# A change to a kernel

A Trainium2 kernel in raw Bass. Each change is traced through the code before it is run; then its result is given, and at the end why.

## The inputs

The reference program's inputs, by name, type and shape:

~~~text
L0_attn_hidden_states: float32 [4, 1024, 128]
L0_attn_W_in: float32 [512, 128]
L0_attn_W_out: float32 [128, 256]
L0_attn_conv_w_fwd: float32 [256, 4]
L0_attn_conv_b_fwd: float32 [256]
L0_attn_Wx_fwd: float32 [96, 256]
L0_attn_Wdt_fwd: float32 [256, 64]
L0_attn_bdt_fwd: float32 [256]
L0_attn_A_log_fwd: float32 [256, 16]
L0_attn_D_fwd: float32 [256]
L0_attn_conv_w_rev: float32 [256, 4]
L0_attn_conv_b_rev: float32 [256]
L0_attn_Wx_rev: float32 [96, 256]
L0_attn_Wdt_rev: float32 [256, 64]
L0_attn_bdt_rev: float32 [256]
L0_attn_A_log_rev: float32 [256, 16]
L0_attn_D_rev: float32 [256]
L0_ffn_weight: float32 [128, 128]
L0_ffn_ln_gamma: float32 [128]
L0_ffn_ln_beta: float32 [128]
~~~

## The kernel

This version passes the check below. Parts that the changes do not touch are left out, as marked.

~~~python
import concourse.bass as bass
from concourse import mybir
from contextlib import ExitStack
BATCH, SEQ, MODEL = 4, 1024, 128
INNER, STATES, TAPS, RANK = 256, 16, 4, 64
P = 128
DT = INNER // P
CHUNK = 512
CHUNKS = SEQ // CHUNK
TT = CHUNK // P
TILES = BATCH * SEQ // P
FWD, REV = 0, 1
GROUPS = ((FWD, 0), (FWD, 1), (REV, 1), (REV, 0))
NG = len(GROUPS)
RING = 4
QUAD, BLOCK = 4, 32
# ... lines 17 to 30 stand in the diff
              (2, 4, 6, 8, 10, 14, 15, 16, 18, 20, 22, 25, 26, 28, 30, 32),
# ... lines 32 to 39 stand in the diff
TOKENS_TAKEN = (10, 0)
# ... lines 41 to 49 stand in the diff
LN1_EPS, LN2_EPS, QUANT_EPS, QB = 1e-5, 1e-3, 1e-5, 128.0
ROUND = 1.5 * 2.0 ** 23
EXP, SILU, SOFTPLUS = "exp_and_others", "silu_and_others", "softplus"
# ... lines 53 to 56 left out
def quad_of(s, n):
    return STATE_QUADS[s][half_of(n)][place_of(n)]
def by_token(s, n):
    return quad_of(s, n) in TOKEN_QUADS[s]
# ... lines 61 to 63 left out
def token_half(b, s, n, e):
    return len(TOKEN_HALVES) * b + TOKEN_HALVES.index((s, n, e))
# ... lines 66 to 69 left out
def turned(b, s, k):
    return token_half(b, s, max(n for n in TOKEN_UNITS[s] if quad_of(s, n) == k), 1) + 1
def products(b, s, k, f=2):
    with_quad = [i for i in range(NG) if k in TOKEN_QUADS[i]]
    return 2 * QUAD * (2 * (len(with_quad) * b + sum(i < s for i in with_quad)) + (f if s in with_quad else 0))
def last_with(b, s, k):
    for i in range(s, s - NG - 1, -1):
        if k in TOKEN_QUADS[i % NG]:
# ... lines 78 to 102 left out
def build(nc, h, w_in, w_out, conv_w_f, conv_b_f, wx_f, wdt_f, bdt_f, alog_f, d_f,
# ... lines 104 to 111 left out
    with ExitStack() as ctx:
        def sb(name, shape, dt=f32):
            return ctx.enter_context(nc.sbuf_tensor(name, shape, dt))
        def pb(name, shape):
            return ctx.enter_context(nc.psum_tensor(name, shape, f32))
        def sem(name):
            return ctx.enter_context(nc.semaphore(name))
        ident = sb("ident", [P, P])
        stack = sb("stack", [P, BLOCK])
        select = sb("select", [P, STATES // QUAD, P])
        w_z_t = sb("w_z_t", [P, INNER])
        w_conv = sb("w_conv", [P, 2, TAPS, INNER])
        w_mix_t = sb("w_mix_t", [P, 4, P])
        wx_rev_t = sb("wx_rev_t", [P, DT, P])
        wdt_t = sb("wdt_t", [P, 2, DT, P])
# ... lines 127 to 129 left out
        bdt = sb("bdt", [P, 2, DT])
        d_col = sb("d_col", [P, 2, DT])
        a_log = sb("a_log", [P, 2, DT, STATES])
        state_of = sb("state_of", [P, QUAD])
        neg_a = sb("neg_a", [P, DT, QUAD, 2, STATES // QUAD])
        gamma_col = sb("gamma_col", [P, 1])
        beta_col = sb("beta_col", [P, 1])
# ... lines 137 to 143 stand in the diff
        xs = sb("xs", [P, 2, DT, CHUNK])
# ... lines 145 to 151 stand in the diff
        b_rep, c_rep = bc_rep[:, :, :, 0, :], bc_rep[:, :, :, 1, :]
        dbx = sb("dbx", [P, DBX_RING, DT, CHUNK])
        hs = sb("hs", [P, RING, DT, CHUNK])
# ... lines 155 to 166 stand in the diff
        neg_mean = sb("neg_mean", [P, TT])
# ... lines 168 to 174 stand in the diff
        w_in_raw = ch[:, 0, :, :].rearrange("p a t -> p (a t)")[:, 0:4 * P].rearrange("p (q m) -> p q m", q=4)
        w_out_raw = ch[:, 1, 0, 0:INNER]
        wx_raw = ch[:, 1, 1, :].rearrange("p (g e) -> p g e", g=2)
        wdt_raw = ch[:, 2, 0, :].rearrange("p (g a r) -> p g a r", g=2, a=DT)
        spread = resid
        a_rows = xn[:, 0:2, :].rearrange("p t m -> p (t m)").rearrange("p (k i) -> p k i", i=QUAD)
# ... lines 181 to 191 left out
        xn_rows = nc.dram_tensor("xn_rows", (P, (BATCH - 1) * SEQ), f32).ap()
        bc_rows = nc.dram_tensor("bc_rows", (NG, STATES, 2, CHUNK), f32).ap()
        y_ps = pb("y_ps", [P, DT, CHUNK])
        da_ps = pb("da_ps", [P, DA_BANKS, CHUNK])
        c_ps = pb("c_ps", [P, 2, CHUNK])
        pre = pb("pre", [P, CHUNK])
# ... lines 198 to 204 stand in the diff
         w_sum, w_sum_all, wq_ready, wq_scaled, bias_last_ready, clipped, out_ps, mv_last_ready,
         rstd_last_ready, final_ready, stored, g_half, last_spread, last_rstd, x1_sum, final_dve,
         dtx_t_ps, dbx_ps, xn_stored, xn_in) = [sem(n) for n in (
# ... lines 208 to 214 stand in the diff
             "w_sum w_sum_all wq_ready wq_scaled bias_last_ready clipped out_ps mv_last_ready "
# ... lines 216 to 222 stand in the diff
        def following(b, s):
            return (b, s + 1) if s + 1 < NG else (b + 1, 0)
        def before(b, s):
            return (b, s - 1) if s else (b - 1, NG - 1)
        def prepares(prepare, b, s, n, last):
            nxt = following(b, s)
            if not (last and s == NG - 1):
                for stage, step in LATER_STAGES.items():
                    if step == n:
                        prepare(*nxt, stage)
            if not (last and s >= NG - 2):
                for stage, step in FIRST_STAGES.items():
                    if step == n:
                        prepare(*following(*nxt), stage)
# ... lines 237 to 239 left out
        def wait_c_product(eng, b, s, n):
            if n in POOL_C[s]:
# ... lines 242 to 244 left out
        def chunk_of(s):
            c = GROUPS[s][1]
            return slice(c * CHUNK, (c + 1) * CHUNK)
        def in_scan_order(ap, s):
            return ap if GROUPS[s][0] == FWD else ap[:, ::-1]
# ... lines 250 to 255 left out
        gamma, inverse, scale_out, scale, limit, minus_limit = (tiny[:, k:k + 1] for k in range(5, 11))
# ... lines 257 to 265 left out
        def _(sp):
# ... lines 267 to 279 left out
            sp.dma_start(h_in[:, 0:TT, :], h_tiles[0][:, 0:TT, :]).then_inc(h_first_in, 16)
            sp.dma_start(h_in[:, TT:2 * TT, :], h_tiles[0][:, TT:2 * TT, :]).then_inc(h_in_ready, 16)
            per_channel(conv_b[:, FWD], conv_b_f).then_inc(conv_b_in, 16)
# ... lines 283 to 287 left out
            for g in (FWD, REV):
                _, _, _, _, bd, al, d = directions[g]
                per_channel(bdt[:, g], bd).then_inc(dt_cols_in, 16)
                sp.dma_start(a_log[:, g], al.rearrange("(a p) n -> p a n", p=P)).then_inc(dt_cols_in, 16)
                per_channel(d_col[:, g], d).then_inc(dt_cols_in, 16)
            sp.dma_start(conv_w[:, REV], conv_w_r.rearrange("(a p) k -> p a k", p=P)).then_inc(cols_in, 16)
            per_channel(conv_b[:, REV], conv_b_r).then_inc(cols_in, 16)
# ... lines 295 to 298 left out
            def store_rows(b, s):
                sp.wait_ge(x_dbl_sb, NG * b + s + 1)
                sp.dma_start(bc_rows[s].rearrange("n c t -> c n t"), x_dbl[0:2 * STATES, s % 2, :]).then_inc(rows_stored, 16)
            def load_step(b, s, r):
                group = NG * b + s
                if group == 0 and r < 2:
                    sp.wait_ge(first_dtx, 1)
                else:
                    sp.wait_ge(dtx_ready, group + 1)
                if group:
                    sp.wait_ge(da_ready, 2 * (UNITS * (group - 1) + last_of_slot(r) + 1))
                    sp.wait_ge(dbx_ready, pool_b(*before(b, s), last_of_slot(r) + 1))
                for e in range(2):
                    k = BLOCK * (2 * (r % 2) + e)
                    rows = step[k:k + BLOCK, r // 2].rearrange("p c t -> p (c t)")
                    for j in range(FAR):
                        to = slice(BLOCK * NEAR * j, BLOCK * NEAR * (j + 1))
                        sp.dma_start(step_rep[to, r, e].rearrange("p c t -> p (c t)"),
                                     rows.unsqueeze(1).to_broadcast([BLOCK, NEAR, 2 * CHUNK])).then_inc(step_in[r], 16)
            def load_bc(b, s, k):
                group = NG * b + s
                sp.wait_ge(rows_stored, 16 * (group + 1))
                if group >= 2:
                    sp.wait_ge(dbx_ready, pool_b(*before(b, s)))
                    sp.wait_ge(ch_pool, pool_c(*before(b, s)))
                for j in range(FAR):
                    to = slice(BLOCK * NEAR * j, BLOCK * NEAR * (j + 1))
                    rows = bc_rows[s, QUAD * k + NEAR * j:QUAD * k + NEAR * (j + 1)].rearrange("n c t -> n (c t)")
                    sp.dma_start(bc_rep[to, s % 2, k].rearrange("p c t -> p (c t)"),
                                 rows.unsqueeze(0).to_broadcast([BLOCK, NEAR, 2 * CHUNK])).then_inc(bc_in[s % 2][k], 16)
            def load_b_cols(b, s):
                group = NG * b + s
                sp.wait_ge(rows_stored, 16 * (group + 1))
                if group >= 2:
                    for k in TOKEN_QUADS[s]:
                        sp.wait_ge(tokens_scaled[k], products(*last_with(*before(*before(b, s)), k), k))
# ... lines 335 to 341 stand in the diff
            def store_xn(e):
                sp.wait_ge(xn_sb, e + 1)
                sp.dma_start(xn_rows[:, xn_columns(e)], xhat_row).then_inc(xn_stored, 16)
# ... lines 345 to 347 left out
            def store_x1(b, h_e):
                e = 2 * b + h_e
                sp.wait_ge(x1_ready, TT * (e + 1))
                sp.dma_start(x1_rows[:, x1_tiles(e), :], xn).then_inc(x1_stored, 16)
            def batch(b, first, last):
                for s in range(NG):
# ... lines 354 to 358 left out
                    if s == 0 and not last:
                        sp.wait_ge(ht_ps, CHUNKS * (b + 1))
                        sp.dma_start(h_in[:], tokens_of(b + 1)).then_inc(h_in_ready, 16)
                    if not (last and s == NG - 1):
                        store_rows(*nxt)
                        for k in range(B_QUADS):
                            load_bc(*nxt, k)
                        load_b_cols(*nxt)
# ... lines 367 to 374 stand in the diff
                        sp.wait_ge(ch_pool, pool_c(b, s))
                        sp.wait_ge(x1_stored, 16 * (2 * BATCH - 2))
                        sp.dma_start(x1_last[:, 0:TILES - 2 * TT, :], x1_rows[:, 0:TILES - 2 * TT, :]).then_inc(x1_in, 16)
                    if last and s == NG - 1:
# ... lines 379 to 381 left out
                        sp.dma_start(xn_t[:, 0:(BATCH - 1) * SEQ], xn_rows).then_inc(xn_in, 16)
# ... lines 383 to 386 left out
                    if s == 0 and not first:
# ... lines 388 to 399 left out
            sp.wait_ge(x1_stored, 16 * (2 * BATCH - 1))
# ... lines 401 to 410 left out
        def _(pool):
# ... lines 412 to 417 left out
            nc.gpsimd.memset(h_t[:, PAD + SEQ:], 0.0).then_inc(pads_ready, 1)
            nc.gpsimd.memset(half[:], -0.5).then_inc(half_ready, 1)
            pool.wait_ge(half_ready, 1)
            def times_b(b, s, n):
                group, r, k = NG * b + s, slot_of(n), quad_of(s, n)
                if place_of(n) == 0:
                    pool.wait_ge(step_in[r], 2 * FAR * 16 * (group + 1))
                if half_of(n) == 0:
                    pool.wait_ge(bc_in[s % 2][k], FAR * 16 * (group // 2 + 1))
# ... lines 427 to 432 left out
            def times_c(b, s, n):
                group, k = NG * b + s, quad_of(s, n)
                pool.wait_ge(bc_in[s % 2][k], FAR * 16 * (group // 2 + 1))
# ... lines 436 to 438 left out
                nc.gpsimd.tensor_tensor(ch[:, n % RING], hs[:, n % RING],
                                        c_rep[:, s % 2, k, :].unsqueeze(1).to_broadcast([P, 2, CHUNK]),
# ... lines 441 to 447 stand in the diff
                        pool.wait_ge(step_in[r], 2 * FAR * 16 * q)
                nc.gpsimd.tensor_tensor(dtx, dt, xs[:, s % 2], ALU.mult).then_inc(dtx_ready, 1)
            def both_norms(e):
# ... lines 451 to 459 left out
                nc.gpsimd.tensor_tensor(rstd[:].rearrange("p l t -> p (l t)"), spread_of[:].rearrange("p l t -> p (l t)"),
                                        half[:, 0:2 * TT], ALU.pow).then_inc(rstd_ready, 1)
                pool.wait_ge(rstd_ready, e + 1)
                nc.gpsimd.tensor_tensor(bias[:], rstd[:], neg_mean[:].unsqueeze(1).to_broadcast([P, 2, TT]),
                                        ALU.mult).then_inc(bias_ready, 1)
            def batch(b, first, last):
                for s in range(NG):
                    for n in range(UNITS):
                        if n - 1 in POOL_C[s]:
# ... lines 469 to 472 left out
                        elif not (last and s == NG - 1):
                            times_b(*following(b, s), n + B_AHEAD - UNITS)
                        if n == LATER_STAGES["dtx"] and not (last and s == NG - 1):
# ... lines 476 to 482 left out
            pool.wait_ge(u_taken, 2)
            pool.wait_ge(xs_ready, 1)
            nc.gpsimd.tensor_tensor(step[:, 1, 1, :], step[:, 1, 0, :], xs[:, 0, 1, :], ALU.mult).then_inc(dtx_ready, 1)
            for n in range(B_AHEAD):
                times_b(0, 0, n)
            def last_norms():
                pool.wait_ge(last_spread, 1)
                nc.gpsimd.tensor_tensor(rstd[:, 1, :], spread_of[:, 1, :], half[:, 0:TT], ALU.pow).then_inc(last_rstd, 1)
# ... lines 491 to 493 left out
                nc.gpsimd.tensor_tensor(rstd[:, 0, :], spread_of[:, 0, :], half[:, 0:TT], ALU.pow).then_inc(rstd_ready, 1)
                pool.wait_ge(rstd_ready, 2 * BATCH)
                nc.gpsimd.tensor_tensor(bias[:, 0, :], rstd[:, 0, :], neg_mean[:], ALU.mult).then_inc(bias_ready, 1)
# ... lines 497 to 512 left out
        def _(act):
            nc.scalar.preload_act_table_set(SILU)
            def copy_ht(b, c):
                act.wait_ge(ht_ps, CHUNKS * b + c + 1)
                bank = c_ps[:, c, :] if isinstance(b, int) and b == 0 else pre[:]
                nc.scalar.copy(h_t[:, PAD + c * CHUNK:PAD + (c + 1) * CHUNK], bank).then_inc(ht_sb, 1)
            def copy_w_conv(g, half):
                act.wait_ge(w_conv_ps, 2 * g + half + 1)
                bank = y_ps[:, half, :] if g == FWD else pre[:]
                nc.scalar.copy(w_conv[:, g, 2 * half:2 * half + 2, :].rearrange("p k e -> p (k e)"), bank).then_inc(w_conv_sb, 1)
            def copy_z(b, j):
                a, c = divmod(j, CHUNKS)
                if j == 0 and not (isinstance(b, int) and b == 0):
                    act.wait_ge(o_ps, CHUNKS * b)
                act.wait_ge(z_ps, DT * CHUNKS * b + j + 1)
                nc.scalar.copy(silu_z[:, a, c * CHUNK:(c + 1) * CHUNK], pre[:]).then_inc(z_raw, 1)
            def prepare(b, s, stage):
                q = NG * b + s
                g, c = GROUPS[s]
                par = s % 2
                zero = isinstance(q, int) and q == 0
                if stage in ("take conv0", "take conv1"):
                    a = int(stage[-1])
                    act.wait_ge(conv_ps, DT * q + a + 1)
                    if a == 0 and not (isinstance(q, int) and q < 2):
                        act.wait_ge(summed, UNITS * (q - 2) + 1)
                        act.wait_ge(dtx_ready, q - 1)
                    bank = c_ps[:, 0, :] if zero and a else pre[:]
                    nc.scalar.activation(xs[:, par, a, :], bank, ACT.Identity, bias=conv_b[:, g, a:a + 1]).then_inc(conv_sb, 1)
                if stage == "silu":
                    act.wait_ge(conv_ps, DT * (q + 1))
                    nc.scalar.activation(xs[:, par, 1, :], pre[:], ACT.Silu, bias=conv_b[:, g, 1:2]).then_inc(conv_sb, 1)
                    act.wait_ge(conv_sb, DT * q)
                    nc.scalar.activation(xs[:, par, 0, :], xs[:, par, 0, :], ACT.Silu).then_inc(xs_ready, 1)
                if stage == "copy x_dbl":
                    act.wait_ge(x_dbl_ps, q + 1)
                    if q >= 2:
                        act.wait_ge(u_ps, 2 * (q - 1))
# ... lines 551 to 571 stand in the diff
                quads, slots = order
                work = [(k, t, i) for k in quads if k in TOKEN_QUADS[s] for t in range(2) for i in range(QUAD)]
                at = slots.index(n)
                for m in range(len(work) * at // len(slots), len(work) * (at + 1) // len(slots)):
                    k, t, i = work[m]
                    if m == 0:
                        act.wait_ge(dtx_t_ps, 2 * group + f + 1)
                        act.wait_ge(b_cols_in[s % 2], 16 * TT * (group // 2 + 1))
                    if f == 0 and t == 0 and i == 0:
# ... lines 581 to 589 stand in the diff
                part = silu_z[:, :, c * CHUNK:(c + 1) * CHUNK]
                nc.scalar.activation(part, part, ACT.Silu).then_inc(silu_z_ready, 1)
            def keep_state(b, s, n):
                act.wait_ge(scanned, DT * (UNITS * (NG * b + s) + n + 2))
                nc.scalar.copy(carry[:, :, n:n + 2].rearrange("p e u -> p u e"),
                               hs[:, n % RING:n % RING + 2, :, last_column(s)]).then_inc(carried, 2)
            def normalise(b_e, h_e):
# ... lines 597 to 602 left out
                for j in range(TT):
                    nc.scalar.activation(xhat[:, j, :], resid[:, j, :], ACT.Identity, scale=rstd[:, 1, j:j + 1],
                                         bias=bias[:, 1, j:j + 1]).then_inc(xn_ready, 1)
            def keep_x1(b_e, h_e):
                e = 2 * b_e + h_e
                if e:
                    act.wait_ge(x1_stored, 16 * e)
                for j in range(TT):
                    nc.scalar.activation(xn[:, j, :], resid[:, j, :], ACT.Identity, scale=rstd[:, 0, j:j + 1],
                                         bias=bias[:, 0, j:j + 1]).then_inc(x1_ready, 1)
            def norm_out(b_e, h_e):
                e = 2 * b_e + h_e
                act.wait_ge(xn_ps, e + 1)
                col = (SEQ * b_e + (1 - h_e) * CHUNK)
# ... lines 617 to 620 left out
                nc.scalar.activation(dst, pre[:], ACT.Identity,
                                     scale=gamma_col[:], bias=beta_col[:]).then_inc(xn_sb, 1)
            def batch(b, first, last):
                for s in range(NG):
                    group = NG * b + s
                    g, c = GROUPS[s]
                    if not first and s == 0:
                        nc.scalar.preload_act_table_set(EXP)
                    for n in range(UNITS):
                        for half in range(EXPS_AFTER[s][n - 1] if n else 0, EXPS_AFTER[s][n]):
                            unit, e = divmod(half, 2)
                            bank = da_ps[:, half % DA_BANKS, :]
                            if by_token(s, unit):
                                j = token_half(b, s, unit, e)
                                bank = da_sb[:, j % DA_SLOTS, :]
                                if j >= DA_SLOTS:
                                    act.wait_ge(scanned, scan_of_token_half(j - DA_SLOTS) + 1)
                            elif half >= DA_BANKS:
                                act.wait_ge(scanned, 2 * UNITS * group + half - DA_BANKS + 1)
                            elif not (first and s == 0):
                                same_bank = max(k for k in range(2 * UNITS) if k % DA_BANKS == half)
                                act.wait_ge(scanned, 2 * UNITS * (group - 1) + same_bank + 1)
                            r, k = slot_of(unit), quad_of(s, unit)
                            if place_of(unit) == 0 and e == 0:
                                act.wait_ge(step_in[r], 2 * FAR * 16 * (group + 1))
                            nc.scalar.activation(bank, dt_rep[:, r, e, :], ACT.Exp,
                                                 scale=neg_a[:, half_of(unit), 2 * (unit % 2) + e, g, k:k + 1]).then_inc(da_ready, 1)
                        if n % 2 and n >= 3 and s in (0, 2):
                            keep_state(b, s, n - 3)
                        elif n == 1 and s in (1, 3):
                            keep_state(b, s - 1, UNITS - 2)
# ... lines 652 to 659 stand in the diff
                        if s == 2 and not last:
                            for c in range(CHUNKS):
                                if n == PROJECTIONS_READ[f"h{c}"]:
                                    copy_ht(b + 1, c)
                        if s == NG - 1 or (s == 0 and not first):
                            of, h_e = (b, 0) if s else (b - 1, 1)
                            if n == CLOSING["scale"]:
                                normalise(of, h_e)
                            if n == CLOSING["keep"]:
                                keep_x1(of, h_e)
                            if n == CLOSING["affine"]:
                                norm_out(of, h_e)
                        if n == CONVOLVE_READ and not (last and s >= NG - 2):
                            prepare(*following(*following(b, s)), "take conv0")
# ... lines 674 to 687 left out
            act.wait_ge(conv_b_in, 16)
            act.wait_ge(conv_ps, 1)
            nc.scalar.activation(xs[:, 0, 0, :], pre[:], ACT.Silu, bias=conv_b[:, FWD, 0:1]).then_inc(conv_sb, 1)
# ... lines 691 to 693 left out
            nc.scalar.activation(xs[:, 0, 1, :], c_ps[:, 0, :], ACT.Silu, bias=conv_b[:, FWD, 1:2]).then_inc(xs_ready, 1)
# ... lines 695 to 697 left out
            for a in range(DT):
                act.wait_ge(u_ps, a + 1)
                nc.scalar.activation(step[:, a, 0, :], c_ps[:, 1, :] if a else pre[:], ACT.Softplus,
                                     bias=bdt[:, FWD, a:a + 1]).then_inc(u_taken, 1)
# ... lines 702 to 712 left out
            nc.scalar.activation(xn_t[:, SEQ * (BATCH - 1):SEQ * (BATCH - 1) + CHUNK], da_ps[:, 2, :], ACT.Identity,
                                 scale=gamma_col[:], bias=beta_col[:]).then_inc(xn_sb, 1)
            act.wait_ge(bias_ready, 2 * BATCH)
            act.wait_ge(x1_stored, 16 * (2 * BATCH - 1))
            for j in range(TT):
                nc.scalar.activation(xn[:, j, :], pre[:, j * P:(j + 1) * P], ACT.Identity, scale=rstd[:, 0, j:j + 1],
                                     bias=bias[:, 0, j:j + 1]).then_inc(x1_ready, 1)
            for c in range(len(LAST_PIECES) - 1):
                act.wait_ge(bias_last_ready, c + 1)
                for j in LAST_PIECES[c]:
                    for t in range(TT):
                        m = j * TT + t
                        ins = nc.scalar.activation(z_last[:, m, :], last_bank(j)[:, t * P:(t + 1) * P], ACT.Identity,
                                                   scale=rstd_last[:, m:m + 1], bias=bias_last[:, m:m + 1])
                ins.then_inc(final_ready, 1)
        @block.vector
        def _(dve):
# ... lines 730 to 735 left out
            nc.vector.tensor_reduce(stack[:], ident[:].rearrange("p (h d l) -> p d h l", h=FAR, l=NEAR), mybir.AxisListType.XY, ALU.add).then_inc(select_ready, 1)
            nc.vector.tensor_copy(select[:].rearrange("p k (h d l) -> p (k h) d l", h=FAR, l=NEAR),
                                  ident[:, STATES:2 * STATES].rearrange("p (k l) -> p k l", l=NEAR).unsqueeze(2)
                                  .to_broadcast([P, STATES // NEAR, BLOCK, NEAR])).then_inc(select_ready, 1)
# ... lines 740 to 757 left out
            nc.vector.tensor_copy(w_conv[:, FWD, 2:4, :].rearrange("p k e -> p (k e)"), y_ps[:, 1, :]).then_inc(w_conv_sb, 1)
# ... lines 759 to 768 left out
            def copy_weights():
# ... lines 770 to 773 left out
                nc.vector.tensor_copy(wdt_t[:].rearrange("p g a m -> p (g a m)"), da_ps[:, 2, :]).then_inc(weights_sb, 1)
                dve.wait_ge(u_taken, 1)
                dve.wait_ge(conv_sb, 1)
                nc.vector.tensor_tensor(step[:, 0, 1, :], step[:, 0, 0, :], xs[:, 0, 0, :], ALU.mult).then_inc(first_dtx, 1)
                dve.wait_ge(weights_ps, 3)
                nc.vector.tensor_copy(wx_rev_t[:].rearrange("p a m -> p (a m)"), da_ps[:, 1, 0:DT * P]).then_inc(weights_sb, 1)
                nc.vector.tensor_copy(w_z_t[:], da_ps[:, 1, INNER:2 * INNER]).then_inc(weights_sb, 1)
# ... lines 781 to 811 left out
            def gate(b, s):
# ... lines 813 to 822 left out
            def residual(b, h_e):
# ... lines 824 to 830 left out
                nc.vector.tensor_tensor(resid, pre[:].rearrange("p (t m) -> p t m", t=TT),
                                        h_res[:, tile0:tile0 + TT, :], ALU.add).then_inc(resid_ready, 1)
            def statistics(b, h_e):
                dve.wait_ge(resid_ready, 2 * b + h_e + 1)
                for j in range(TT):
                    nc.vector.bn_stats(stats[:, j, :], resid[:, j, :]).then_inc(stats_ready, 1)
            def mean(b, h_e):
# ... lines 838 to 851 left out
            def batch(b, first, last):
                for s in range(NG):
# ... lines 854 to 856 left out
                    for n in range(UNITS):
                        for e in range(2):
# ... lines 859 to 861 left out
                            if by_token(s, n):
                                j = token_half(b, s, n, e)
                                dve.wait_ge(dbx_ps, j + 1)
                                factor, term = da_sb[:, j % DA_SLOTS, :], factor
                            if e == 0:
# ... lines 867 to 870 left out
                                elif group:
                                    wait_c_product(dve, *before(b, s), n - RING + UNITS)
# ... lines 873 to 924 left out
            for j in range(TT):
                nc.vector.bn_stats(stats[:, j, :], pre[:, j * P:(j + 1) * P]).then_inc(stats_ready, 1)
# ... lines 927 to 948 left out
            nc.vector.scalar_tensor_tensor(scale, inverse, QB, scale_out, ALU.mult, ALU.mult).then_inc(small_dve, 1)
# ... lines 950 to 955 left out
            nc.vector.tensor_scalar(w_q_scaled, w_q[:], scale, None, ALU.mult).then_inc(wq_scaled, 1)
            for j in VECTOR_CLIPS[1:]:
                clip(nc.vector, j).then_inc(clipped, 1)
            def last_statistics(c):
                for j in LAST_PIECES[c]:
                    dve.wait_ge(out_ps, LAST_ORDER.index(j) + 1)
# ... lines 962 to 990 left out
        def _(pe):
            pe.wait_ge(ident_ready, 1)
            def transpose_scaled(g, half):
                pe.wait_ge(scaled_ready, 2 * g + half + 1)
                bank = y_ps[:, half, :] if g == FWD else pre[:]
                for k in range(2 * half, 2 * half + 2):
                    for a in range(DT):
                        at = ((k % 2) * DT + a) * P
                        ins = nc.tensor.transpose(bank[:, at:at + P], w_scaled[g][:, k, a, :], ident[:])
                ins.then_inc(w_conv_ps, 1)
# ... lines 1001 to 1019 left out
            def transpose_h(b, c):
                if c == 0 and isinstance(b, int) and b == 0:
                    pe.wait_ge(h_first_in, 16)
                elif c == 0 or (isinstance(b, int) and b == 0):
                    pe.wait_ge(h_in_ready, 16 * (b + 1))
# ... lines 1025 to 1031 stand in the diff
                for t in range(TT):
                    ins = nc.tensor.transpose(bank[:, t * P:(t + 1) * P], h_in[:, c * TT + t, :], ident[:])
                ins.then_inc(ht_ps, 1)
            def project_z(b, j, first=False):
                a, c = divmod(j, CHUNKS)
                if j == 0 and first:
                    pe.wait_ge(w_conv_sb, 4)
# ... lines 1039 to 1045 stand in the diff
                                 h_t[:, PAD + c * CHUNK:PAD + (c + 1) * CHUNK], start=True, stop=True).then_inc(z_ps, 1)
            def convolve(b, s, a, pre_before, taps=range(TAPS)):
                g, c = GROUPS[s]
                q = NG * b + s
                bank = pre[:]
                if a and not q:
                    bank = c_ps[:, 0, :]
                if taps[0] == 0 and a == 0:
                    pe.wait_ge(ht_sb, CHUNKS * (b + 1) if q else 1)
                    pe.wait_ge(w_conv_sb, 2 * (g + 1))
                    pe.wait_ge(*pre_before)
                elif taps[0] == 0 and q:
                    pe.wait_ge(conv_sb, DT * q)
                for k in taps:
                    at = c * CHUNK + (k if g == FWD else 2 * PAD - k)
                    ins = nc.tensor.matmul(bank, w_conv[:, g, k, a * P:(a + 1) * P], h_t[:, at:at + CHUNK],
# ... lines 1062 to 1064 left out
            def make_first_x_dbl():
                pe.wait_ge(weights_sb, 1)
                pe.wait_ge(conv_sb, 1)
                nc.tensor.matmul(pre[:], wx_half(FWD, 0), xs[:, 0, 0, :], start=True, stop=False)
                pe.wait_ge(xs_ready, 1)
                nc.tensor.matmul(pre[:], wx_half(FWD, 1), xs[:, 0, 1, :], start=False, stop=True).then_inc(x_dbl_ps, 1)
            def make_x_dbl(b, s, pre_before=None):
                g, c = GROUPS[s]
# ... lines 1073 to 1075 left out
                for a in range(DT):
                    ins = nc.tensor.matmul(pre[:], wx_half(g, a), xs[:, s % 2, a, :], start=a == 0, stop=a == DT - 1)
                ins.then_inc(x_dbl_ps, 1)
            def replicate_a():
                pe.wait_ge(dt_cols_in, 16 * 6)
                for a in range(DT):
                    for j in range(QUAD):
                        at = (QUAD * a + j) * 2 * STATES
                        ins = nc.tensor.matmul(da_ps[:, 0, at:at + 2 * STATES], spread[:, j, :], a_log[:, :, a, :], start=True, stop=True)
# ... lines 1085 to 1098 stand in the diff
                    pe.wait_ge(x_dbl_sb, group + 1)
                if n or group:
                    pe.wait_ge(ch_vector, vector_c(b, s, n))
                nc.tensor.matmul(c_ps[:, 0, :], select[:, quad_of(s, n), :], x_dbl[:, s % 2, :],
                                 start=True, stop=True).then_inc(c_ps_ready, 1)
            def add_units(b, s, n):
                wait_c_product(pe, b, s, n)
                wait_c_product(pe, b, s, n + 1)
                for m in (n, n + 1):
                    for e in range(2):
                        ins = nc.tensor.matmul(y_ps[column_block(m, e), half_of(m), :], stack[:], ch[:, m % RING, e, :],
                                               start=False, stop=place_of(m) == STATES // QUAD - 1 and s != 1)
                    ins.then_inc(summed, 1)
            def start_sum(b, s, first):
                g, c = GROUPS[s]
                if s == 0 and first:
                    pe.wait_ge(weights_sb, 2)
                    pe.wait_ge(diag_ready, 4)
                elif s == 0:
                    pe.wait_ge(g_ready, CHUNKS * b)
                elif s == 1:
                    pe.wait_ge(y_saved, b + 1)
                elif s == 3:
                    pe.wait_ge(g_ready, CHUNKS * b + 1)
# ... lines 1123 to 1126 left out
            def output_product(b, h_e, last):
                e = 2 * b + h_e
                pe.wait_ge(g_ready, e + 1)
# ... lines 1130 to 1140 stand in the diff
                        ins = nc.tensor.matmul(pre[:, t * P:(t + 1) * P], silu_z[:, a, at:at + P],
                                               w_mix_t[:, a, :], start=a == 0, stop=a == DT - 1)
                ins.then_inc(o_ps, 1)
            def take_tokens(b, s, f):
                group = NG * b + s
                pe.wait_ge(dtx_ready, group + 1)
                if group == 0:
                    pe.wait_ge(first_dtx, 1)
                    pe.wait_ge(u_taken, 2)
                if 2 * group + f:
                    of = (b, s) if f else before(b, s)
                    for k in TOKEN_QUADS[of[1]]:
                        pe.wait_ge(tokens_scaled[k], products(*of, k, 1 if f else 2))
                for t in range(2):
                    for a in range(DT):
                        ins = nc.tensor.transpose(c_ps[:, 1, t * INNER + a * P:t * INNER + (a + 1) * P],
                                                  dtx[:, a, (2 * f + t) * P:(2 * f + t + 1) * P], ident[:])
                ins.then_inc(dtx_t_ps, 1)
            def turn_tokens(b, s, n, e):
                group = NG * b + s
                half = 2 * n + e
                pe.wait_ge(tokens_scaled[quad_of(s, n)], products(b, s, quad_of(s, n)))
                pe.wait_ge(scanned, 2 * UNITS * group + half - DA_BANKS + 1)
                at = QUAD * half_of(n) + 2 * (n % 2) + e
                for t in range(TT):
                    ins = nc.tensor.transpose(da_ps[:, half % DA_BANKS, t * P:(t + 1) * P],
                                              dbx_tok[quad_of(s, n)][:, t, at].rearrange("p h d l -> p (h d l)"), ident[:])
                ins.then_inc(dbx_ps, 1)
            def transpose_norm(b, h_e):
                e = 2 * b + h_e
                pe.wait_ge(xn_ready, TT * (e + 1))
                if isinstance(b, int) and b == BATCH - 1:
                    pe.wait_ge(resid_ready, e + 1)
# ... lines 1174 to 1177 left out
                for t in range(TT):
                    ins = nc.tensor.transpose(pre[:, t * P:(t + 1) * P], xhat[:, t, :], ident[:])
                ins.then_inc(xn_ps, 1)
            def batch(b, first, last):
                before_conv = ((z_raw, DT * CHUNKS * b + 2), (z_raw, DT * CHUNKS * (b + 1)),
                               (ht_sb, CHUNKS * (b + 2)), (resid_ready, 2 * b + 1))
                before_x_dbl = ((xn_sb, 2 * b) if not first else None, None, None, (xn_sb, 2 * b + 1))
                for s in range(NG):
                    for n in range(UNITS):
# ... lines 1187 to 1191 left out
                        if not (last and s == NG - 1):
                            for a in range(DT):
                                if n == LATER_STAGES[f"u{a}"]:
# ... lines 1195 to 1198 left out
                        if s == NG - 1 or (s == 0 and not first):
                            of, h_e = (b, 0) if s else (b - 1, 1)
                            if n == CLOSING["output"]:
# ... lines 1202 to 1211 stand in the diff
                        if s == 2 and not last:
                            for c in range(CHUNKS):
                                if n == PROJECTIONS[f"h{c}"]:
                                    transpose_h(b + 1, c)
                        if n == FIRST_STAGES["x_dbl"] and not (last and s >= NG - 2):
                            make_x_dbl(*following(*following(b, s)), before_x_dbl[s])
                        if n == 1 and NG * b + s:
                            add_units(*before(b, s), UNITS - 2)
                        if n == CLOSING["start sum"]:
                            start_sum(b, s, first)
# ... lines 1222 to 1293 left out
            for i, j in enumerate(LAST_ORDER):
                if j in VECTOR_CLIPS:
                    pe.wait_ge(clipped, VECTOR_CLIPS.index(j) + 1)
                else:
                    pe.wait_ge(clipped_pool, (*POOL_CLIPS[0], *POOL_CLIPS[1]).index(j) + 1)
                if j == LAST_ORDER[-1]:
                    start_last(j)
                bank = last_bank(j)
# ... lines 1302 to 1323 left out
~~~

## The check

Each version is built for the chip and then run in the instruction-level simulator with its race detector on. The run must end, and the outputs must be finite and agree with the reference within bounds. A version can fail by a data race, a semaphore race, a deadlock, NaN or inf, wrong values, a read of memory that it has not written, or a refusal by the build. The simulator fills memory that was never written with NaN and refuses most reads of bytes that still belong to an earlier tile.

## Change 1, to the kernel above

~~~diff
--- before.py
+++ after.py
@@ -17,14 +17,14 @@
 NEAR = 2
 FAR = QUAD // NEAR
 UNITS = STATES // QUAD * INNER // BLOCK // 2
-TRANSPOSE_REV, COPY_REV = (4, 5), (5, 6)
+TRANSPOSE_REV, COPY_REV = 5, 6
 FIRST_STAGES = {"silu": 10, "x_dbl": 13}
-LATER_STAGES = {"copy x_dbl": 0, "u0": 1, "u1": 2, "take u0": 2, "take u1": 3, "softplus": 5, "dtx": 7}
+LATER_STAGES = {"copy x_dbl": 0, "u0": 3, "u1": 4, "softplus": 5, "dtx": 7}
 CONVOLVE = (7, 7, 8, 8)
 CONVOLVE_READ = 8
-PROJECTIONS = {"z0": 6, "z1": 6, "z2": 3, "z3": 6, "h0": 3, "h1": 4}
-PROJECTIONS_READ = {"z0": 6, "z1": 6, "z2": 5, "z3": 7, "h0": 4, "h1": 6}
-CLOSING = {"save": 3, "start sum": 3, "gate": 2, "output": 4, "residual": 5, "mean": 6, "deviation": 6,
+PROJECTIONS = {"z0": 6, "z1": 6, "z2": 5, "z3": 6, "h0": 5, "h1": 6}
+PROJECTIONS_READ = {"z0": 6, "z1": 7, "z2": 6, "z3": 7, "h0": 6, "h1": 7}
+CLOSING = {"save": 3, "start sum": 3, "gate": 2, "output": 5, "residual": 6, "mean": 7, "deviation": 7,
            "scale": 8, "keep": 9, "transpose": 10, "affine": 13, "largest": 15}
 EXPS_AFTER = ((2, 4, 6, 8, 10, 14, 14, 16, 18, 24, 24, 24, 26, 28, 30, 32),
               (2, 4, 6, 8, 10, 14, 14, 16, 18, 24, 24, 24, 26, 28, 30, 32),
@@ -32,8 +32,9 @@
               (2, 4, 6, 8, 10, 12, 14, 16, 18, 24, 24, 25, 26, 28, 30, 32))
 B_AHEAD = 3
 DA_BANKS = 3
-STATE_QUADS = (((0, 1, 2, 3), (0, 3, 1, 2)),) * NG
-TOKEN_QUADS = ((3,),) * NG
+ONE_QUAD, TWO_QUADS = ((0, 1, 2, 3), (0, 3, 1, 2)), ((0, 1, 2, 3), (0, 3, 2, 1))
+STATE_QUADS = (ONE_QUAD, TWO_QUADS, TWO_QUADS, ONE_QUAD)
+TOKEN_QUADS = ((3,), (3, 2), (3, 2), (3,))
 B_QUADS = STATES // QUAD - 1
 DA_SLOTS = 4
 DBX_RING = 4
@@ -41,9 +42,7 @@
 TOKENS_SCALED = (((3, 2), (12, 13, 14, 15)), ((2, 3), (0, 1, 2, 3, 4)))
 FIRST_TOKENS_TAKEN = 1
 FIRST_TOKENS_SCALED = (((3,), (0, 1)), ((3,), (2, 3)))
-POOL_C = ((0, 1, 3, 8, 9, 12, 13),
-          (0, 2, 4, 5, 8, 9, 12, 13),
-          (0, 1, 4, 5, 9, 12, 13),
+POOL_C = ((0, 1, 4, 5, 8, 9, 12, 13), (0, 1, 2, 3, 4, 5, 8, 9, 12, 13), (0, 1, 2, 3, 4, 5, 8, 9, 12, 13),
           (0, 1, 4, 5, 8, 9, 12, 14))
 NPC = sum(len(units) for units in POOL_C)
 NVC = NG * UNITS - NPC
@@ -137,7 +136,6 @@
         w_raw = sb("w_raw", [P, P])
         w_q = sb("w_q", [P, P])
         h_in = sb("h_in", [P, SEQ // P, P])
-        h_res = sb("h_res", [P, SEQ // P, P])[:, :, :]
         PAD = TAPS - 1
         h_t = sb("h_t", [P, PAD + SEQ + PAD])
         silu_z = sb("silu_z", [P, DT, SEQ])
@@ -145,7 +143,6 @@
         step = sb("step", [P, DT, 2, CHUNK])
         dt, dtx = step[:, :, 0, :], step[:, :, 1, :]
         x_dbl = sb("x_dbl", [P, 2, CHUNK])
-        u = sb("u", [P, DT, CHUNK])
         step_rep = sb("step_rep", [P, 2 * DT, 2, 2, CHUNK])
         dt_rep, dtx_rep = step_rep[:, :, :, 0, :], step_rep[:, :, :, 1, :]
         bc_rep = sb("bc_rep", [P, 2, B_QUADS, 2, CHUNK])
@@ -155,12 +152,14 @@
         ch = sb("ch", [P, RING, DT, CHUNK])
         carry = sb("carry", [P, 2, UNITS])
         y_fwd = sb("y_fwd", [P, DT, CHUNK])
-        b_cols = sb("b_cols", [P, 2, TT, QUAD])
-        dbx_tok = {3: sb("dbx_tok", [P, TT, INNER // BLOCK, FAR, BLOCK, NEAR])}
+        b_cols = sb("b_cols", [P, 2, TT, 2 * QUAD])
+        dbx_tok = {k: sb(f"dbx_tok_{k}", [P, TT, INNER // BLOCK, FAR, BLOCK, NEAR]) for k in (2, 3)}
+        between = dbx_tok[2][:].rearrange("p t a h d l -> p (t a h d l)")
         da_sb = sb("da_sb", [P, DA_SLOTS, CHUNK])
         w_scaled = [y_fwd[:, :, :].rearrange("p a (k m) -> p (a k) m", m=P).rearrange("p (k a) m -> p k a m", a=DT),
                     silu_z[:, 1, :].rearrange("p (k a m) -> p k a m", a=DT, m=P)]
-        resid = sb("resid", [P, TT, P])[:, :, :]
+        h_res = between[:, 0:SEQ].rearrange("p (t m) -> p t m", m=P)
+        resid = between[:, SEQ:SEQ + CHUNK].rearrange("p (t m) -> p t m", m=P)
         stats = sb("stats", [P, TT, 6])
         mv = sb("mv", [P, TT, 2])
         spread_of = sb("spread_of", [P, 2, TT])
@@ -168,7 +167,7 @@
         rstd = sb("rstd", [P, 2, TT])
         bias = sb("bias", [P, 2, TT])
         xhat = sb("xhat", [P, TT, P])
-        xn = sb("xn", [P, TT, P])[:, :, :]
+        xn = between[:, SEQ + CHUNK:SEQ + 2 * CHUNK].rearrange("p (t m) -> p t m", m=P)
         part_max = sb("part_max", [P, TILES // TT])
         half = sb("half", [P, TILES])
         tiny = sb("tiny", [P, 16])
@@ -198,7 +197,7 @@
         (w_in_in, conv_in, w_raw_in, weights_in, dt_cols_in, cols_in, ident_zero, ident_ready, pads_ready, raw_zero, half_ready, small_dve, select_ready, weights_ps,
          weights_sb, a_ps, a_log_ready, a_exp, a_ready, diag_ready, h_in_ready, h_res_ready, ht_ps, ht_sb, z_ps,
          z_raw, silu_z_ready, scaled_ready, w_conv_ps, w_conv_sb, conv_ps, conv_sb, xs_ready, x_dbl_ps, x_dbl_sb,
-         u_ps, u_taken, dt_ready, dtx_ready, first_dtx, conv_b_in, h_first_in,
+         u_ps, u_taken, dtx_ready, first_dtx, conv_b_in, h_first_in,
          rows_stored, dbx_ready, da_ready, scanned, carried, c_ps_ready, ch_vector,
          ch_pool, summed, y_saved, g_ready, o_ps, resid_ready, stats_ready, mv_ready,
          spread_ready, rstd_ready, bias_ready, x1_ready, x1_stored, x1_in, xn_ready, xn_ps, xn_sb, max_ready, all_max, ones_ready, limits_ready, clipped_pool,
@@ -208,7 +207,7 @@
              "w_in_in conv_in w_raw_in weights_in dt_cols_in cols_in ident_zero ident_ready pads_ready raw_zero half_ready small_dve select_ready weights_ps "
              "weights_sb a_ps a_log_ready a_exp a_ready diag_ready h_in_ready h_res_ready ht_ps ht_sb z_ps "
              "z_raw silu_z_ready scaled_ready w_conv_ps w_conv_sb conv_ps conv_sb xs_ready x_dbl_ps x_dbl_sb "
-             "u_ps u_taken dt_ready dtx_ready first_dtx conv_b_in h_first_in "
+             "u_ps u_taken dtx_ready first_dtx conv_b_in h_first_in "
              "rows_stored dbx_ready da_ready scanned carried c_ps_ready ch_vector "
              "ch_pool summed y_saved g_ready o_ps resid_ready stats_ready mv_ready "
              "spread_ready rstd_ready bias_ready x1_ready x1_stored x1_in xn_ready xn_ps xn_sb max_ready all_max ones_ready limits_ready clipped_pool "
@@ -216,7 +215,7 @@
              "rstd_last_ready final_ready stored g_half last_spread last_rstd x1_sum final_dve "
              "dtx_t_ps dbx_ps xn_stored xn_in").split()]
         bc_in = [[sem(f"bc_in{half}_{k}") for k in range(B_QUADS)] for half in range(2)]
-        tokens_scaled = {k: sem(f"tokens_scaled{k}") for k in (3,)}
+        tokens_scaled = {k: sem(f"tokens_scaled{k}") for k in (2, 3)}
         b_cols_in = [sem(f"b_cols_in{half}") for half in range(2)]
         step_in = [sem(f"step_in{r}") for r in range(2 * DT)]
         block = ctx.enter_context(nc.Block())
@@ -335,7 +334,7 @@
                 first = min(TOKEN_QUADS[s])
                 rows = bc_rows[s, QUAD * first:, 0, :]
                 for t in range(TT):
-                    sp.dma_start(b_cols[:, s % 2, t, QUAD * (first - 3):], rows[:, t * P:(t + 1) * P].rearrange("i p -> p i"),
+                    sp.dma_start(b_cols[:, s % 2, t, QUAD * (first - 2):], rows[:, t * P:(t + 1) * P].rearrange("i p -> p i"),
                                  allow_slow_non_contiguous=True).then_inc(b_cols_in[s % 2], 16)
             def xn_columns(e):
                 return slice(SEQ * (e // 2) + (1 - e % 2) * CHUNK, SEQ * (e // 2) + (2 - e % 2) * CHUNK)
@@ -367,8 +366,7 @@
                         load_step(*nxt, 0)
                         load_step(*nxt, 1)
                     if s == 2:
-                        if b:
-                            sp.wait_ge(resid_ready, CHUNKS * b)
+                        sp.wait_ge(dbx_ps, turned(b, s, 2))
                         sp.dma_start(h_res, tokens_of(b)).then_inc(h_res_ready, 16)
                     if last and s == NG - 1:
                         sp.wait_ge(dbx_ready, pool_b(b, s))
@@ -441,7 +439,7 @@
                                         ALU.mult).then_inc(ch_pool, 1)
             def times_step(b, s):
                 q = NG * b + s
-                pool.wait_ge(dt_ready, q)
+                pool.wait_ge(u_taken, 2 * (q + 1))
                 pool.wait_ge(xs_ready, q + 1)
                 if q:
                     for r in range(2 * DT):
@@ -551,21 +549,17 @@
                         act.wait_ge(rows_stored, 16 * (q - 1))
                         act.wait_ge(c_ps_ready, c_banks(*divmod(q - 1, NG)))
                     nc.scalar.copy(x_dbl[:, par, :], pre[:]).then_inc(x_dbl_sb, 1)
-                if stage in ("take u0", "take u1"):
-                    a = int(stage[-1])
-                    act.wait_ge(u_ps, 2 * q + a + 1)
-                    if q >= 2 and a == 0:
-                        act.wait_ge(dt_ready, q - 1)
-                    nc.scalar.activation(u[:, a], pre[:], ACT.Identity, bias=bdt[:, g, a:a + 1]).then_inc(u_taken, 1)
                 if stage == "softplus":
-                    act.wait_ge(u_taken, 2 * (q + 1))
                     if q:
                         for k in range(2 * DT):
                             act.wait_ge(step_in[k], 2 * FAR * 16 * q)
                         act.wait_ge(dtx_ready, q)
                         act.wait_ge(dtx_t_ps, 2 * q)
                     nc.scalar.preload_act_table_set(SOFTPLUS)
-                    nc.scalar.activation(dt, u[:], ACT.Softplus).then_inc(dt_ready, 1)
+                    for a in range(DT):
+                        act.wait_ge(u_ps, 2 * q + a + 1)
+                        nc.scalar.activation(dt[:, a], c_ps[:, 1, :] if a else pre[:], ACT.Softplus,
+                                             bias=bdt[:, g, a:a + 1]).then_inc(u_taken, 1)
                     nc.scalar.preload_act_table_set(EXP)
             def scale_tokens(b, s, f, n, order):
                 group = NG * b + s
@@ -581,9 +575,12 @@
                         before_it = last_with(*before(b, s), k)
                         if before_it[0] >= 0:
                             act.wait_ge(dbx_ps, turned(*before_it, k))
+                        if k == 2 and s == 1 and b:
+                            act.wait_ge(resid_ready, CHUNKS * b)
+                            act.wait_ge(x1_stored, 16 * CHUNKS * b)
                     nc.scalar.activation(dbx_tok[k][:, 2 * f + t, :, i // NEAR, :, i % NEAR],
                                          c_ps[:, 1, t * INNER:(t + 1) * INNER].rearrange("p (a d) -> p a d", d=BLOCK), ACT.Identity,
-                                         scale=b_cols[:, s % 2, 2 * f + t, QUAD * (k - 3) + i:QUAD * (k - 3) + i + 1]
+                                         scale=b_cols[:, s % 2, 2 * f + t, QUAD * (k - 2) + i:QUAD * (k - 2) + i + 1]
                                          ).then_inc(tokens_scaled[k], 1)
             def silu_of_z(b, c):
                 act.wait_ge(z_raw, DT * CHUNKS * (b + 1))
@@ -652,8 +649,9 @@
                         if n == CLOSING["save"] and s == 1:
                             act.wait_ge(summed, UNITS * group)
                             nc.scalar.copy(y_fwd[:], y_ps[:]).then_inc(y_saved, 1)
-                        if first and s == 0 and n in COPY_REV:
-                            copy_w_conv(REV, COPY_REV.index(n))
+                        if first and s == 0 and n == COPY_REV:
+                            for half in range(2):
+                                copy_w_conv(REV, half)
                         for j in range(DT * CHUNKS):
                             if n == PROJECTIONS_READ[f"z{j}"] and s == j // 2:
                                 copy_z(b, j)
@@ -1025,7 +1023,7 @@
                 if c == 0:
                     if not (isinstance(b, int) and b == 0):
                         pe.wait_ge(z_raw, DT * CHUNKS * b)
-                        pe.wait_ge(u_taken, 2 * (NG * b))
+                        pe.wait_ge(u_taken, 2 * (NG * b) - 1)
                 elif not (isinstance(b, int) and b == 0):
                     pe.wait_ge(ht_sb, CHUNKS * b + c)
                 bank = c_ps[:, c, :] if isinstance(b, int) and b == 0 else pre[:]
@@ -1039,7 +1037,7 @@
                 elif j == 0:
                     pe.wait_ge(resid_ready, CHUNKS * b)
                 elif j == 2:
-                    pe.wait_ge(u_taken, 2 * (NG * b + 3))
+                    pe.wait_ge(u_taken, 2 * (NG * b + 3) - 1)
                 else:
                     pe.wait_ge(z_raw, DT * CHUNKS * b + j)
                 nc.tensor.matmul(pre[:], w_z_t[:, a * P:(a + 1) * P],
@@ -1085,14 +1083,12 @@
                 ins.then_inc(a_ps, 1)
             def make_u(b, s, a):
                 q = NG * b + s
-                bank = pre[:]
                 if a == 0:
                     pe.wait_ge(x_dbl_sb, q + 1)
-                elif isinstance(q, int) and q == 0:
-                    bank = c_ps[:, 1, :]
-                else:
-                    pe.wait_ge(u_taken, 2 * q + 1)
-                nc.tensor.matmul(bank, wdt_t[:, GROUPS[s][0], a, :], x_dbl[:, s % 2, :], start=True, stop=True).then_inc(u_ps, 1)
+                elif q:
+                    for k in TOKEN_QUADS[before(b, s)[1]]:
+                        pe.wait_ge(tokens_scaled[k], products(*before(b, s), k))
+                nc.tensor.matmul(c_ps[:, 1, :] if a else pre[:], wdt_t[:, GROUPS[s][0], a, :], x_dbl[:, s % 2, :], start=True, stop=True).then_inc(u_ps, 1)
             def broadcast_c(b, s, n):
                 group = NG * b + s
                 if n == 0:
@@ -1130,11 +1126,11 @@
                 if h_e == 0 and last:
                     pe.wait_ge(u_taken, 2 * NG * BATCH)
                 elif h_e == 0:
-                    pe.wait_ge(u_taken, 2 * (NG * (b + 1) + 1))
+                    pe.wait_ge(u_taken, 2 * (NG * (b + 1) + 1) - 1)
                 elif last:
                     pe.wait_ge(xn_sb, e)
                 else:
-                    pe.wait_ge(u_taken, 2 * (NG * (b + 1) + 2))
+                    pe.wait_ge(u_taken, 2 * (NG * (b + 1) + 2) - 1)
                 for t in range(TT):
                     for a in range(DT):
                         at = (1 - h_e) * CHUNK + t * P
@@ -1202,10 +1198,10 @@
                                 output_product(of, h_e, last and s == NG - 1)
                             if n == CLOSING["transpose"]:
                                 transpose_norm(of, h_e)
-                        if first and s == 0 and n in TRANSPOSE_REV:
-                            half = TRANSPOSE_REV.index(n)
-                            pe.wait_ge(*((w_conv_sb, 2 + half) if half else (u_taken, 2 * 2)))
-                            transpose_scaled(REV, half)
+                        if first and s == 0 and n == TRANSPOSE_REV:
+                            for half in range(2):
+                                pe.wait_ge(*((w_conv_sb, 2 + half) if half else (u_taken, 2 * 2 - 1)))
+                                transpose_scaled(REV, half)
                         for j in range(DT * CHUNKS):
                             if n == PROJECTIONS[f"z{j}"] and s == j // 2:
                                 project_z(b, j, first)
~~~

### Trace

1. Hunks in order.
- REV weights: both halves transposed at n=5 and copied at n=6.
- Stages: "take u0/u1" removed; u0 at 3, u1 at 4.
- Projections and closings: z2/h0 5, z3/h1 6; output 5, residual 6, mean/deviation 7.
- STATE_QUADS/TOKEN_QUADS: groups 1 and 2 send quads 3 and 2 through tokens. POOL_C is new.
- SBUF: own `h_res`, `u`, `resid`, `xn` go. `b_cols` is 8 wide, `dbx_tok` has two tiles, and `between` (dbx_tok[2]) holds h_res, resid and xn.
- Semaphores: `dt_ready` goes, tokens_scaled[2] comes.
- b_cols DMA offset; h_res load wait; Pool waits on u_taken; softplus reads PSUM directly; scale_tokens gets two waits; index k-2.
- PE u_taken waits are one lower; make_u a=1 writes c_ps[:,1].

2. Space. The new tile is 4·8·2·32·2·4 = 16384 B; removed are 4096+4096+2048+2048 = 12288 B; b_cols gains 128 B. Printed buffers after the change:
- ident to wdt_t: 512+128+2048+1024+8192+2048+1024+2048 = 17024.
- bdt to beta_col 568, w_raw and w_q 1024, h_in 4096, h_t 4120, silu_z 8192: 35024.
- xs 8192, step 8192, x_dbl 4096, step_rep 32768, bc_rep 24576: 112848.
- dbx, hs, ch 49152 (ring 4), carry 128, y_fwd 4096, b_cols 256, dbx_tok 32768, da_sb 8192: 207440.
- Statistics 240, xhat 2048, part_max 32, half 128, tiny 64: 209952.
The Trainium skill's SBUF page gives about 208 KiB usable. That leaves about 2,900 B for lines 127-129 and 181-191, which are left out. No overflow is shown, but the margin is thin.

3. Quads per unit. The printed uses fit units 0-7 as half 0 and 8-15 as half 1, two units a place. ONE_QUAD then gives tokens 6,7,10,11. TWO_QUADS gives 4,5 (quad 2), 6,7 (3), 10,11 (3), 12,13 (2). Does POOL_C ever name quad 3, absent from c_rep with B_QUADS=3? The lists for s=1,2 have 0-5,8,9,12,13; s=0 has 0,1,4,5,8,9,12,13; s=3 has 14 (quad 2). None includes 6,7,10,11. Closed.

4. b_cols. For first=3 the slice is 4:8 and rows are 12:16, four each. For first=2 it is 0:8 with rows 8:16. The scale index is 4..7 for quad 3 and 0..3 for quad 2. Overwrites: group 3 writes only 4:8 of parity 1 and waits for quad 3 of group 1; group 1's quad-2 columns are disjoint. Group (b,1) waits for quad 2 of (b-1,2), later than reader (b-1,1). Group (b,2) waits for (b-1,2). For (0,2) with k=2, last_with reaches batch -1 and products is 8·(2·(-2+1)+2)=0, a trivial wait. Closed.

5. c_ps[:,1] is shared by u1 and token transposes. make_u(a=1) for q runs at n=4 of group q-1 and waits `tokens_scaled[k] >= products(*before(b, s), k)` for every quad of that group. Those products end at ACT n=4 at the latest: in groups 1 and 2, 16 items over five slots go 3,3,3,3,4. ACT's softplus reads at n=5. The next `take_tokens` at n=10 waits `dtx_ready, group + 1`, and Pool's dtx waits `u_taken, 2 * (q + 1)`. So the read ends before the overwrite. The f=1 take at n=0 waits products with f=1. Closed in both directions.

6. pre. u0 at n=3 waits x_dbl_sb, which follows the read. Its reader is the first softplus, u_taken 2q+1. Waits: z2 at s=1 feeds q=4b+2, 2q+1=8b+5, and `2*(NG*b+3)-1`=8b+5. transpose_h(b') at s=2 has q=4b'-1 and needs 8b'-1, as written. Output h_e=0 at s=3 has q=4(b+1) and needs 8(b+1)+1, as written. Output h_e=1 has q=4(b+1)+1 and needs 8(b+1)+3, as written. The REV wait is 3, q=1's first half. All match.

7. Does the REV pair deadlock? PE at n=5 waits u_taken 3 (ACT n=5), writes half 0, then waits w_conv_sb 3. ACT at n=6 copies half 0 on w_conv_ps 3, then waits for 4. PE then supplies it. ACT's softplus needs u_ps from PE n=4 and dtx_t_ps 2, both earlier. z0 waits w_conv_sb 4 at n=6. Closed.

8. The softplus now reads PSUM while writing `dt[:, a]`. ACT may read PSUM and write SBUF. Its step_in, dtx_ready and dtx_t_ps waits still precede it, and Pool's dtx write follows through u_taken. Nothing printed still names dt_ready or u.

9. Token exponentials with DA_SLOTS=4. In s=1, unit 6 (j=4,5) is issued at n=5 and waits for the scan of unit 4. Unit 4 needs its turn, which needs quad-2 products: f=1 orders (2,3), so eight quad-2 items end by n=2. Units 10,11 at n=9 wait for scans of 6,7; 12 at n=12 for 10; 13 at n=13 for 11. In s=2, half 24 at n=11 waits for unit 10. All those scans precede in DVE order. PE's turn placement, lines 1187-1191, is left out; the printed turn waits are tokens_scaled and a scan three halves back.

10. The aliases in dbx_tok[2]. Last quad-2 turn of a batch: unit 13 of group 2. SP waits `dbx_ps, turned(b, s, 2)` and then loads h_res. Is SP then stuck on something unit 13 needs? What follows is group 3's loads, not needed by it. Residual (b,0) is at s=3 n=6, (b,1) at next s=0 n=6. Whether residual waits h_res_ready is in left-out lines the diff does not alter.

11. First quad-2 write of the next batch: scale_tokens for s=1, f=0 runs in s=0 at n=12..15 with order (3,2). Items 0-7 are quad 3 at n=12,13; quad 2 begins at n=14. It waits `resid_ready, CHUNKS * b` and `x1_stored, 16 * CHUNKS * b`. The first ends reads of h_res. keep_x1 reads resid at n=9, and its result's store covers that read and the DMA's read of xn. normalise is earlier on ACT; statistics feed rstd and bias. Could the x1_stored wait deadlock if SP first stores xn, needing xn_sb? norm_out is at n=13, before n=14, so that order also completes. For b=0, `spread` in resid is read by PE before a_ps, which feeds neg_a and the earlier exponentials.

12. Between s=1 and s=2, quad 2 is rewritten at n=14 after `turned` of unit 13. That turn needs scans through half 24, whose exponential is issued at n=12. No cycle.

13. Closing chain in s=0: output at PE n=5, residual at DVE n=6, z0 at PE n=6 on resid_ready, ACT copy at n=6. DVE's unit 6 needs halves 12,13, issued at ACT n=5. z1 waits z_raw and is copied at n=7; convolve follows at 7. In s=3 convolve waits resid_ready 2b+1, given at n=6. No cycle in printed lines.

14. Weighing. No fault was established. Riskiest is the reuse of dbx_tok[2] for h_res, resid and xn; it closes by `dbx_ps, turned(b, s, 2)` on one side and the resid_ready and x1_stored waits on the other. Remaining doubt lies in the margin of about 2,900 B and the unseen turn placement. The forecast is a pass.

Verdict before the run: it passes the check (chance of passing: 82 in 100).

### Result

The version passed the check.

## Why change 1 passed

A near version deadlocked:

~~~text
DeadlockException: Deadlock detected!
simulate(): machine quiescent with 6 timeline(s) still parked — deadlock:
  Core 0: ACT waits for PE, PE waits for ACT.
  Core 0: ACT is stuck at I-2279 (TensorCopy, kernel.py:520): w_conv_ps (Sem128) is 2 and must be >= 3. PE I-7092 (Matmult, kernel.py:996) would add 1, but comes 4 instructions after I-7088, where PE is stuck; 1 more instruction would add to it.
  Core 0: PE is stuck at I-7088 (EventSemaphore, just before kernel.py:996): u_taken (Sem136) is 2 and must be >= 4. ACT I-2288 (Activation, kernel.py:561) would add 1, but comes 5 instructions after I-2279, where ACT is stuck; 29 more instructions would add to it.
[cut]
~~~

From that version to this one:

~~~diff
--- before.py
+++ after.py
@@ -18,12 +18,12 @@
 FAR = QUAD // NEAR
 UNITS = STATES // QUAD * INNER // BLOCK // 2
-TRANSPOSE_REV, COPY_REV = (4, 5), (5, 6)
+TRANSPOSE_REV, COPY_REV = 5, 6
 FIRST_STAGES = {"silu": 10, "x_dbl": 13}
 LATER_STAGES = {"copy x_dbl": 0, "u0": 3, "u1": 4, "softplus": 5, "dtx": 7}
 CONVOLVE = (7, 7, 8, 8)
 CONVOLVE_READ = 8
-PROJECTIONS = {"z0": 6, "z1": 6, "z2": 3, "z3": 6, "h0": 3, "h1": 4}
-PROJECTIONS_READ = {"z0": 6, "z1": 6, "z2": 5, "z3": 7, "h0": 4, "h1": 6}
-CLOSING = {"save": 3, "start sum": 3, "gate": 2, "output": 4, "residual": 5, "mean": 6, "deviation": 6,
+PROJECTIONS = {"z0": 6, "z1": 6, "z2": 5, "z3": 6, "h0": 5, "h1": 6}
+PROJECTIONS_READ = {"z0": 6, "z1": 7, "z2": 6, "z3": 7, "h0": 6, "h1": 7}
+CLOSING = {"save": 3, "start sum": 3, "gate": 2, "output": 5, "residual": 6, "mean": 7, "deviation": 7,
            "scale": 8, "keep": 9, "transpose": 10, "affine": 13, "largest": 15}
 EXPS_AFTER = ((2, 4, 6, 8, 10, 14, 14, 16, 18, 24, 24, 24, 26, 28, 30, 32),
@@ -650,6 +650,7 @@
                             act.wait_ge(summed, UNITS * group)
                             nc.scalar.copy(y_fwd[:], y_ps[:]).then_inc(y_saved, 1)
-                        if first and s == 0 and n in COPY_REV:
-                            copy_w_conv(REV, COPY_REV.index(n))
+                        if first and s == 0 and n == COPY_REV:
+                            for half in range(2):
+                                copy_w_conv(REV, half)
                         for j in range(DT * CHUNKS):
                             if n == PROJECTIONS_READ[f"z{j}"] and s == j // 2:
@@ -1198,8 +1199,8 @@
                             if n == CLOSING["transpose"]:
                                 transpose_norm(of, h_e)
-                        if first and s == 0 and n in TRANSPOSE_REV:
-                            half = TRANSPOSE_REV.index(n)
-                            pe.wait_ge(*((w_conv_sb, 2 + half) if half else (u_taken, 2 * 2)))
-                            transpose_scaled(REV, half)
+                        if first and s == 0 and n == TRANSPOSE_REV:
+                            for half in range(2):
+                                pe.wait_ge(*((w_conv_sb, 2 + half) if half else (u_taken, 2 * 2 - 1)))
+                                transpose_scaled(REV, half)
                         for j in range(DT * CHUNKS):
                             if n == PROJECTIONS[f"z{j}"] and s == j // 2:
~~~

The point most easily broken is the order of the REV weight turn against the softplus. With `u` gone, the softplus itself reads `pre`, which `transpose_scaled(REV, half)` overwrites, so PE must wait for ACT at n=5.

The near version kept `TRANSPOSE_REV, COPY_REV = (4, 5), (5, 6)`. PE at n=4 waited `(u_taken, 2 * 2)`. ACT at n=5 issued `copy_w_conv(REV, 0)` ahead of the softplus and waited for `w_conv_ps` 3.

The message names that cycle. I-2279 is stuck with `w_conv_ps` at 2. I-7088 is stuck with `u_taken` at 2, needing 4, and I-2288, which would add 1, comes 5 instructions after I-2279.

The passing version has `TRANSPOSE_REV, COPY_REV = 5, 6`. ACT runs both softplus halves at n=5 before any REV copy. Their `u_ps` inputs come from PE at n=3 and n=4, ahead of the turn. PE waits for `u_taken` 3, turns half 0, and waits for `w_conv_sb` 3, which ACT gives at n=6; half 1 then follows.

The deciding rule comes from the code: on two in-order streams, a wait must not need an increment placed behind an instruction that waits on it. The message confirms it.

On a chip. No chip run of this version is shown, and a pass in the simulator leaves that open.

The trace in hindsight. The forecast was right. Step 7 decided it: it placed the turn at PE n=5, the softplus at ACT n=5 and the copies at ACT n=6, and found no cycle. Step 6 gave the matching value 3.

Step 9 is false in "unit 6 (j=4,5)". `token_half` indexes over all groups, and group 0 takes 8 token halves, so with the list in group order group 1's unit 6 has j=12,13 in batch 0. The slot wait still falls on unit 4.

The closing doubts are settled for the build and the simulator: the margin of about 2,900 B and the placement of the turns. Step 2 (lines 127-129, 181-191), step 9 (`turn_tokens` calls) and step 10 (residual's wait) rested on left-out lines.

To carry over. When a change removes a staging copy and moves the last read of a shared PSUM bank to a later step, check that the bank's next writer and that writer's consumer move too, so that the consumer's wait does not stand ahead of the read on its own engine.
